# A change to a kernel

A Trainium2 kernel in raw Bass. Each change is traced through the code before it is run; then its result is given, and at the end why.

## The inputs

From the reference program:

~~~python
kernel_name = 'mk_xattn_ffn_d1_seqx_r4_dea7b6'
~~~

The reference program's inputs, by name, type and shape:

~~~text
x: float32 [4, 512, 256]
ctx_1024: float32 [4, 1024, 256]
L0_xattn_gamma_x: float32 [256]
L0_xattn_beta_x: float32 [256]
L0_xattn_gamma_l: float32 [256]
L0_xattn_beta_l: float32 [256]
L0_xattn_Wq: float32 [256, 512]
L0_xattn_Wkv: float32 [256, 1024]
L0_xattn_Wo: float32 [512, 256]
L0_ffn_w_gate: float32 [768, 256]
L0_ffn_w_up: float32 [768, 256]
L0_ffn_w_down: float32 [256, 768]
~~~

## The kernel

This version passes the check below. Parts that the changes do not touch are left out, as marked.

~~~python
from contextlib import ExitStack
import concourse.bass as bass
from concourse import mybir
F32 = mybir.dt.float32
F32R = mybir.dt.float32r
ALU = mybir.AluOpType
ACT = mybir.ActivationFunctionType
AX = mybir.AxisListType
B, NQ, NC, D = 4, 512, 1024, 256
H, HD = 8, 64
INNER = H * HD
NK = NC + NQ
QT = NQ // 128
KT = NK // 128
PAIRS = H // 2
DK = D // 128
FF = 768
BLK = 32
EPS = 1e-5
SCALE = float(HD) ** -0.5
KC = KT // QT
MAGIC = 1.5 * 2.0 ** 23
QMAX = 32767.0
NT = B * NQ // 128
TOK = B * NQ
OT = FF // 128
NW = OT * D
def slot_jobs(l, last):
    p, fin = l // 2 + 1, (l - 3) // 2
    if l in (6, 7):
        s = ([[("WO", 1, 1), ("LN", 0, 0)], [("LN", 0, 1), ("LN", 1, 0)], [("Q", p, 0), ("LN", 1, 1)], [("K", p, 0), ("LN", 2, 0)]]
             if l == 6 else
             [[("LN", 2, 1), ("K", p, 2)], [("K", p, 1), ("V", p, 0)], [("RB", fin, 0), ("VT", p, 0)], [("V", p, 1), ("WO", fin, 0)]])
    elif l % 2 == 0:
        s = [[("WO", fin, 1), ("K", p, 0)], [("Q", p, 0)], [("K", p, 1)], [("V", p, 0)]]
        if l in (0, 8):
            s = [[("WO", 2 if l == 8 else -1, 1), ("K", p, 0)], [("VT", p - 1, 1), ("V", p - 1, 2)],
                 [("VT", p - 1, 2), ("Q", p, 0)], [("K", p, 1), ("V", p, 0)]]
    else:
        s = [[("VT", p, 0), ("K", p, 2)], [("V", p, 1), ("RB", fin, 0)], [("VT", p, 1), ("V", p, 2)], [("VT", p, 2), ("WO", fin, 0)]]
    s = [list(x) for x in s]
    behind = [[], [], [], []]
    if l == 9:
        behind[3] = [("WO", fin, 1)]
    def kept(k):
        if k[0] in ("RB", "WO"):
            return k[1] >= 0
        return not last or (k[0] != "LN" and k[1] < PAIRS)
    weights = {(6, 3): [(0, 0), (0, 1)], (7, 0): [(0, 2), (0, 3)], (7, 1): [(1, 0), (1, 1)], (7, 2): [(1, 2)],
               (7, 3): [(1, 3)], (8, 0): [(2, 0)], (8, 1): [(2, 1), (2, 2)], (8, 2): [(2, 3)]} if last else {}
    return [([k for k in s[qt] if kept(k)] + [("WT", i, j) for i, j in weights.get((l, qt), [])], behind[qt])
            for qt in range(QT)]
FIRST_JOBS = [("LN", 0, 0), ("LN", 0, 1), ("LN", 1, 0), ("LN", 1, 1), ("Q", 0, 0), ("LN", 2, 0), ("LN", 2, 1),
              ("K", 0, 0), ("K", 0, 1), ("K", 0, 2), ("V", 0, 0), ("VT", 0, 0), ("V", 0, 1)]
V_WEIGHTS = {(0, 1): 1, (1, 3): 2, (3, 3): 3, (5, 3): 4, (8, 1): 5, (9, 3): 6}
W_SCALE = {(6, 0): 0, (6, 2): 1, (7, 1): 2}
W_ROUND = {(6, 1): 0, (6, 3): 1, (7, 2): 2}
TOKEN_STATS = {(8, 2): 0, (8, 3): 1, (9, 0): 2}
def count_jobs(ls, last):
    return sum(len(k) for l in ls for s in slot_jobs(l, last) for k in s)
JOBS_BEFORE = len(FIRST_JOBS) + count_jobs(range(0, 2), False)
JOBS_BATCH = count_jobs(range(2, 10), False)
assert JOBS_BEFORE % 2 == 0 and JOBS_BATCH % 2 == 0
def shared_memory(nc, st):
    def sb(name, shape, dt=F32):
        return st.enter_context(nc.sbuf_tensor(name, shape, dt))
    return (sb("wgh", [128, DK * 2 * FF], F32R), sb("wgl", [128, DK * 2 * FF], F32R),
            sb("wdh", [128, OT * D], F32R), sb("wdl", [128, 4 * NQ], F32R),
            sb("xs", [128, QT * NK]), sb("fb", [128, NQ]), sb("ident", [128, 128]))
class TokenStats:
    def __init__(self, small):
        at = 6 * (NW // BLK)
        def take(n):
            nonlocal at
            at += n
            return small[:, at - n:at]
        self.stat = take(NT * 6).rearrange("p (t s) -> p t s", s=6)
        self.mv = take(NT * 2).rearrange("p (t s) -> p t s", s=2)
        self.ve, self.rstd = take(NT), take(NT)
        self.ends = take(2 * NT)
    def gather(self, dve, xs, t0, t1, link):
        rows = xs[:, t0 * D:t1 * D].rearrange("p (t d) -> p t d", d=D)
        for t in range(t0, t1):
            ins = dve.bn_stats(self.stat[:, t, :], rows[:, t - t0, :])
        link(ins)
        dve.tensor_reduce(self.ends[:, t0:t1], rows, AX.X, ALU.max)
        dve.tensor_reduce(self.ends[:, NT + t0:NT + t1], rows, AX.X, ALU.min)
        for t in range(t0, t1):
            ins = dve.bn_aggr(self.mv[:, t, :], self.stat[:, t, :])
        return ins
def build_attention(nc, shared, x, ctx_in, g_x, b_x, g_l, b_l, Wq, Wkv, Wo, Wg, Wu, Wd, cos, sin, eye, x1):
    wgh, wgl, wdh, wdl, xs, fb, ident = shared
    with ExitStack() as st:
        def sb(name, shape, dt=F32):
            return st.enter_context(nc.sbuf_tensor(name, shape, dt))
        def ps(name, shape):
            return st.enter_context(nc.psum_tensor(name, shape, F32))
        def sem(name):
            return st.enter_context(nc.semaphore(name))
        xnh, xnl = (t[:, :].rearrange("p (k n) -> p k n", k=DK) for t in (wgh, wgl))
        wraw = sb("wraw", [128, DK, 3, 128])
        wh, wl = (wdh[:, i * 768:(i + 1) * 768].rearrange("p (k c n) -> p k c n", k=DK, c=3) for i in range(2))
        keys = [sb(f"keys{i}", [128, 2, NK], F32R) for i in range(2)]
        vals = [sb(f"vals{i}", [128, KT, 2, 2, HD], F32R) for i in range(2)]
        qs = [sb(f"qs{i}", [128, 2, 2, NQ], F32R) for i in range(2)]
        prob = [xs[:, :].rearrange("p (q n) -> p q n", q=QT), sb("prob1", [128, QT, NK])]
        pth = sb("pth", [128, 2, NQ], F32R)
        ptl = sb("ptl", [128, 2, NQ], F32R)
        parts = [wdl[:, i * 2 * NQ:(i + 1) * 2 * NQ].rearrange("p (t n) -> p t n", t=2) for i in range(2)]
        ktmp = sb("ktmp", [128, 3 * NQ])
        kraw, rot, kcos = (ktmp[:, i * NQ:(i + 1) * NQ] for i in range(3))
        vt = sb("vt", [128, NQ])
        oc = sb("oc", [128, NQ])
        osum = sb("osum", [128, NQ])
        oh = sb("oh", [128, NQ], F32R)
        ol = sb("ol", [128, NQ], F32R)
        woh = sb("woh", [128, PAIRS, D], F32R)
        wol = sb("wol", [128, PAIRS, D], F32R)
        xacc = sb("xacc", [128, QT, D])
        toks = sb("toks", [128, 2 * QT * D])
        tok = [toks[:, i * QT * D:(i + 1) * QT * D].rearrange("p (t d) -> p t d", d=D) for i in range(2)]
        cs = sb("cs", [128, 2 * NC])
        cos_s, sin_s = cs[:, 0:NC], cs[:, NC:2 * NC]
        fw_raw = toks[:, 0:NW]
        fw_tmp = [cs[:, 0:NW], ktmp[:, 0:NW], cs[:, 0:NW]]
        fw_scale = [[fb[:, (2 * i + a) * (NW // BLK):][:, 0:NW // BLK] for a in range(2)] for i in range(3)]
        gb = sb("gb", [128, 2, 2, DK])
        stat = sb("stat", [128, 2, 6])
        mv = sb("mv", [128, 2, QT, 2])
        lnt = sb("lnt", [128, 4, QT])
        nmax = sb("nmax", [128, 4])
        carry = sb("carry", [128, 5])
        negh, one = carry[:, 2:3], carry[:, 3:4]
        sums = sb("sums", [128, 2, QT, 2])
        S = ps("S", [128, NK])
        PT = [ps(f"PT{i}", [128, NQ]) for i in range(2)]
        O = ps("O", [128, NQ])
        J = [ps(f"J{i}", [128, NQ]) for i in range(2)]
        const_in = sem("const_in")
        wo_in = sem("wo_in")
        negh_set = sem("negh_set")
        wqk_in, wv_in = sem("wqk_in"), sem("wv_in")
        wqk_hi, wv_hi = sem("wqk_hi"), sem("wv_hi")
        wqk_done, wv_done = sem("wqk_done"), sem("wv_done")
        wo_hi, wo_done = sem("wo_hi"), sem("wo_done")
        tok_in = [sem(f"tok_in{i}") for i in range(2)]
        stat_done, mv_done = sem("stat_done"), sem("mv_done")
        ln_step, tok_done = sem("ln_step"), sem("tok_done")
        xn_hi, xn_full, xn_done = sem("xn_hi"), sem("xn_full"), sem("xn_done")
        job_ready = sem("job_ready")
        job_done = [sem(f"job_done{i}") for i in range(2)]
        part_hi = sem("part_hi")
        kraw_done, rot_done, k_step = sem("kraw_done"), sem("rot_done"), sem("k_step")
        dealt = [sem(f"dealt{i}") for i in range(2)]
        v_hi = sem("v_hi")
        s_ready, max_done, exp_done = sem("s_ready"), sem("max_done"), sem("exp_done")
        t_ready, ph_done, pl_done, pv_done = sem("t_ready"), sem("ph_done"), sem("pl_done"), sem("pv_done")
        oc_done, os_done = sem("oc_done"), sem("os_done")
        rinv_done, rb_done = sem("rinv_done"), sem("rb_done")
        oh_done, ol_done = sem("oh_done"), sem("ol_done")
        xacc_in, x1_out, xs_in = sem("xacc_in"), sem("x1_out"), sem("xs_in")
        fw_in, fw_step, fw_scales, fw_scaled = sem("fw_in"), sem("fw_step"), sem("fw_scales"), sem("fw_scaled")
        fw_rounded, fw_done, fw_hi = sem("fw_rounded"), sem("fw_done"), sem("fw_hi")
        ts_step, ts_done, ve_done = sem("ts_step"), sem("ts_done"), sem("ve_done")
        ts = TokenStats(fb)
        def wait(eng, s, value):
            if isinstance(value, int) and value <= 0:
                return
            eng.wait_ge(s, value)
        STEPS = 11
        class Jobs:
            def __init__(self):
                self.at = 0
                self.turns_b = 0
            def take(self, b):
                c = self.at
                self.at += 1
                self.bank = (c % 2)
                self.n = c + JOBS_BATCH * b if not isinstance(b, int) else c
                self.turn = c // 2 + (JOBS_BATCH // 2) * b if not isinstance(b, int) else c // 2
                return self
        def program(eng, slot, first, batch_start=None, batch_end=None):
            jobs = Jobs()
            first(jobs)
            for l in range(0, 2):
                for qt in range(QT):
                    slot(0, l, qt, False, slot_jobs(l, False)[qt], jobs)
            assert jobs.at == JOBS_BEFORE
            with eng.Fori(0, B - 1) as b:
                if batch_start:
                    batch_start(b)
                for l in range(2, 10):
                    for qt in range(QT):
                        slot(b, l, qt, False, slot_jobs(l, False)[qt], jobs)
                if batch_end:
                    batch_end(b, jobs)
            jobs.at = JOBS_BEFORE + JOBS_BATCH * (B - 1)
            b = B - 1
            if batch_start:
                batch_start(b)
            for l in range(2, 10):
                for qt in range(QT):
                    slot(b, l, qt, True, slot_jobs(l, True)[qt], jobs)
            if batch_end:
                batch_end(b, jobs)
        def weight_part(part, i, j):
            if i == 2:
                return (wdh, wdl)[part][:, j * 384:(j + 1) * 384]
            return (wgh, wgl)[part][:, (j // 2 * 2 + i) * FF + j % 2 * 384:][:, 0:384]
        def lin(b, per, const):
            return b * per + const
        def has_scores(l, last):
            return not (last and l >= H)
        def has_tiles(l, last):
            return l >= 1 and not (last and l > H)
        def rotate(eng, b, p, i, j):
            n = lin(b, 4 * 2 * PAIRS, 4 * (2 * p + i))
            wait(eng, rot_done, lin(b, 64 * 2 * PAIRS, 64 * (2 * p + i + 1)))
            eng.tensor_tensor(rot, rot, sin_s[:, i * NQ:(i + 1) * NQ], ALU.mult).then_inc(k_step, 1)
            wait(eng, k_step, n + 1)
            wait(eng, job_done[j.bank], j.turn + 1)
            wait(eng, dealt[1], lin(b, 64 * 2 * PAIRS, 64 * (2 * p + i)))
            eng.tensor_tensor(parts[1][:, 0, :], kcos, rot, ALU.add).then_inc(k_step, 1)
            wait(eng, k_step, n + 2)
            eng.tensor_tensor(kcos, kcos, rot, ALU.add).then_inc(k_step, 1)
            wait(eng, k_step, n + 3)
            eng.tensor_tensor(parts[1][:, 1, :], kcos, parts[1][:, 0, :].bitcast(F32), ALU.subtract).then_inc(k_step, 1)
        block = st.enter_context(nc.Block())
        @block.sync
        def _(sp):
            def load_tok(batch, grp):
                slot = grp % 2
                src = x[bass.ds(batch * QT, QT)] if grp == 0 else \
                    ctx_in[bass.ds(batch * (NC // 128) + (grp - 1) * QT, QT)]
                sp.dma_start(tok[slot][:, :, :], src.rearrange("t p d -> p t d")).then_inc(tok_in[slot], 16)
            def load_wqk(pn, p):
                wait(sp, wqk_done, pn)
                c = p % PAIRS * 128
                sp.dma_start(wraw[:, :, 0, :], Wq.rearrange("(k p) n -> p k n", p=128)[:, :, c:c + 128]).then_inc(wqk_in, 16)
                sp.dma_start(wraw[:, :, 1, :], Wkv.rearrange("(k p) n -> p k n", p=128)[:, :, c:c + 128]).then_inc(wqk_in, 16)
            def load_wv(pn, p):
                wait(sp, wv_done, pn)
                c = INNER + p % PAIRS * 128
                sp.dma_start(wraw[:, :, 2, :], Wkv.rearrange("(k p) n -> p k n", p=128)[:, :, c:c + 128]).then_inc(wv_in, 16)
            def load_xacc(batch):
                sp.dma_start(xacc[:, :, :], x[bass.ds(batch * QT, QT)].rearrange("t p d -> p t d")).then_inc(xacc_in, 16)
            load_tok(0, 0)
            load_tok(0, 1)
            sp.dma_start(ident[:, :], eye).then_inc(const_in, 16)
            for i, (g, bt) in enumerate(((g_x, b_x), (g_l, b_l))):
                sp.dma_start(gb[:, i, 0, :], g.rearrange("(k p) -> p k", p=128), allow_slow_non_contiguous=True).then_inc(const_in, 16)
                sp.dma_start(gb[:, i, 1, :], bt.rearrange("(k p) -> p k", p=128), allow_slow_non_contiguous=True).then_inc(const_in, 16)
            load_wqk(0, 0)
            load_wv(0, 0)
            sp.dma_start(cos_s[:, :], cos).then_inc(const_in, 16)
            sp.dma_start(sin_s[:, :], sin).then_inc(const_in, 16)
            sp.dma_start(prob[0][:, 0, 0:PAIRS * D].rearrange("p (k n) -> p k n", k=PAIRS),
                         Wo.rearrange("(k p) n -> p k n", p=128)).then_inc(wo_in, 16)
            def job(b, l, last, k, j):
                kind, p, i = k
                if kind in "QK":
                    m = {("Q", 0): 0, ("K", 0): 1, ("K", 2): 2, ("K", 1): 3}[(kind, i)]
                    s = m % 2
                    if kind == "K" and i < 2:
                        wait(sp, kraw_done, lin(b, 2 * PAIRS, 2 * p + i + 1))
                        for q in range(4):
                            o = q ^ 1
                            sp.dma_start(rot[32 * q:32 * q + 32, :], kraw[32 * o:32 * o + 32, :]).then_inc(rot_done, 16)
                        wait(sp, k_step, lin(b, 4 * 2 * PAIRS, 4 * (2 * p + i + 1)))
                    else:
                        wait(sp, job_done[j.bank], j.turn + 1)
                    for h in range(2):
                        for t in range(2):
                            if kind == "Q":
                                sp.dma_start(qs[p % 2][64 * t:64 * t + 64, h, :, :].bitcast(F32),
                                             parts[s][64 * h:64 * h + 64, :, :].bitcast(F32)).then_inc(dealt[s], 16)
                            else:
                                sp.dma_start(keys[p % 2][64 * t:64 * t + 64, h, i * NQ:(i + 1) * NQ].bitcast(F32),
                                             parts[s][64 * h:64 * h + 64, t, :].bitcast(F32)).then_inc(dealt[s], 16)
                if kind == "LN" and p == 0 and i == DK - 1:
                    wait(sp, job_ready, j.n + 1)
                    nb = b + 1 if l is not None else 0
                    load_tok(nb, 2)
            def load_fw(i):
                if i:
                    wait(sp, fw_scaled, i)
                sp.dma_start(fw_raw.rearrange("p (t n) -> p t n", n=(D, D, FF)[i]),
                             (Wg, Wu, Wd)[i].rearrange("(t p) n -> p t n", p=128)).then_inc(fw_in, 16)
            def slot(b, l, qt, last, js, jobs):
# ... lines 290 to 292 left out
                if last and (l, qt) == (8, 0):
                    wait(sp, t_ready, KT * (H * b + 7))
                    for i in range(B - 1):
                        sp.dma_start(xs[:, i * QT * D:(i + 1) * QT * D].rearrange("p (t d) -> p t d", d=D),
                                     x1[i * QT:(i + 1) * QT].rearrange("t p d -> p t d")).then_inc(xs_in, 16)
                if qt == 0 and l % 2 == 1 and not (last and l // 2 + 2 >= PAIRS):
                    load_wqk(lin(b, PAIRS, l // 2 + 2), l // 2 + 2)
                if qt == 0:
                    for (head, _), pair in V_WEIGHTS.items():
                        if head == l and not (last and pair >= PAIRS):
                            load_wv(lin(b, PAIRS, pair), pair)
                for ks in js:
                    for k in ks:
                        job(b, l, last, k, jobs.take(b))
            def first(jobs):
                for k in FIRST_JOBS:
                    job(0, None, False, k, jobs.take(0))
                load_wqk(1, 1)
                load_xacc(0)
            def batch_start(b):
                if not isinstance(b, int):
                    wait(sp, s_ready, lin(b, 4 * H, 4 * 2 + 1))
                    load_tok(b + 1, 0)
                    load_tok(b + 1, 1)
                else:
                    wait(sp, s_ready, 4 * H * b + 4 * 2 + 1)
                    load_fw(0)
            def batch_end(b, jobs):
                if isinstance(b, int):
                    return
                c = jobs.at - 1
                wait(sp, job_done[c % 2], (c // 2 + 1 + (JOBS_BATCH // 2) * b) if not isinstance(b, int) else c // 2 + 1)
                wait(sp, job_done[(c - 1) % 2], ((c - 1) // 2 + 1 + (JOBS_BATCH // 2) * b) if not isinstance(b, int) else (c - 1) // 2 + 1)
                sp.dma_start(x1[bass.ds(b * QT, QT)].rearrange("t p d -> p t d"), xacc[:, :, :]).then_inc(x1_out, 16)
                sp.wait_ge(x1_out, b * 16 + 16)
                load_xacc(b + 1)
# ... lines 329 to 332 left out
        def _(pe):
            def three(out, lh, ll, rh, rl, n=DK):
                steps = [(a, c, k) for k in range(n) for a, c in ((lh, rh), (ll, rh), (lh, rl))]
                for i, (a, c, k) in enumerate(steps):
                    mm = pe.matmul(out, a(k), c(k), start=i == 0, stop=i == len(steps) - 1)
                return mm
            def job(b, l, k, j):
                kind, p, i = k
                wait(pe, job_done[j.bank], j.turn)
                out = J[j.bank]
                if kind == "LN":
                    nb = b + 1 if l is not None else 0
                    wait(pe, tok_done, nb * 3 + p + 1)
                    for t in range(QT):
                        mm = pe.transpose(out[:, t * 128:(t + 1) * 128], tok[p % 2][:, t, i * 128:(i + 1) * 128], ident[:, :])
                elif kind in "QKV":
                    pn = lin(b, PAIRS, p)
                    w = {"Q": 0, "K": 1, "V": 2}[kind]
                    wait(pe, wv_done if kind == "V" else wqk_done, pn + 1)
                    nb = b + p // PAIRS
                    grp = {"Q": 1, "K": (2, 3, 1)[i], "V": 3}[kind]
                    wait(pe, xn_done, nb * (3 * DK) + DK * grp)
                    c = NC if kind == "Q" else i * NQ
                    mm = three(out[:, :], lambda k: wh[:, k, w, :], lambda k: wl[:, k, w, :],
                               lambda k: xnh[:, k, c:c + NQ], lambda k: xnl[:, k, c:c + NQ])
                elif kind == "VT":
                    wait(pe, job_done[v_bank[0]], v_turn[0])
                    for t in range(4):
                        mm = pe.transpose(out[:, t * 128:(t + 1) * 128], vt[:, t * 128:(t + 1) * 128], ident[:, :])
                elif kind == "RB":
                    wait(pe, rb_done, lin(b, PAIRS, p + 1))
                    for t in range(QT):
                        mm = pe.transpose(out[:, t * 128:(t + 1) * 128], oc[:, t * 128:(t + 1) * 128], ident[:, :])
                elif kind == "WT":
                    wait(pe, fw_done, p + 1)
                    for t in range(3):
                        n = 3 * i + t
                        col = n % OT * D + n // OT * 128 if p < 2 else n % DK * FF + n // DK * 128
                        mm = pe.transpose(out[:, t * 128:(t + 1) * 128], fw_tmp[p][:, col:col + 128], ident[:, :])
                elif kind == "WO":
                    wait(pe, ol_done, lin(b, PAIRS, p + 1))
                    for t in range(2):
                        qt = 2 * i + t
                        mm = three(out[:, t * D:(t + 1) * D], lambda k: oh[:, qt * 128:(qt + 1) * 128],
                                   lambda k: ol[:, qt * 128:(qt + 1) * 128],
                                   lambda k: woh[:, p % PAIRS, :], lambda k: wol[:, p % PAIRS, :], 1)
                if kind == "V":
                    v_bank[0], v_turn[0] = j.bank, j.turn + 1
                mm.then_inc(job_ready, 1)
            v_bank, v_turn = [0], [0]
            def values(g, c, kt, h, par):
                wait(pe, pl_done, c + 1)
                if kt == 0:
                    wait(pe, os_done, g)
                v = vals[par][:, kt, h, :, :].rearrange("p a d -> p (a d)")
                pe.matmul(O[:, :], v, pth[:, kt % 2, :], start=kt == 0, stop=False)
                pe.matmul(O[:, :], v, ptl[:, kt % 2, :], start=False, stop=kt == KT - 1).then_inc(pv_done, 1)
            def slot(b, l, qt, last, js, jobs):
# ... lines 391 to 403 left out
                def turn(k):
                    if has_tiles(l, last):
                        kt = KC * qt + k
                        wait(pe, pl_done, lin(b, KT * H, KT * pl + kt) - 1)
                        for q in range(QT):
                            mm = pe.transpose(PT[kt % 2][:, q * 128:(q + 1) * 128],
                                              prob[pl % 2][:, q, kt * 128:(kt + 1) * 128], ident[:, :])
                        mm.then_inc(t_ready, 1)
                def weigh(k):
                    kt = KC * qt + k
                    vl, vkt = (pl, kt) if kt >= 0 else (pl - 1, KT - 1)
                    if vl >= 0 and not (last and vl >= H):
                        values(lin(b, H, vl), lin(b, KT * H, KT * vl + vkt), vkt, vl % 2, vl // 2 % 2)
                if qt == 0 and has_tiles(l, last):
# ... lines 418 to 431 left out
            def first(jobs):
                wait(pe, const_in, 16 * 7)
                for k in FIRST_JOBS:
                    job(0, None, k, jobs.take(0))
            program(pe, slot, first)
        @block.scalar
        def _(act):
            def split_wqk(pn):
                wait(act, wqk_in, 32 * (pn + 1))
                nc.scalar.activation(wh[:, :, 0:2, :], wraw[:, :, 0:2, :], ACT.Copy).then_inc(wqk_hi, 1)
            def split_wv(pn):
                wait(act, wv_in, 16 * (pn + 1))
                nc.scalar.activation(wh[:, :, 2, :], wraw[:, :, 2, :], ACT.Copy).then_inc(wv_hi, 1)
            def job(b, l, k, j):
                kind, p, i = k
                src = J[j.bank]
                if kind == "LN":
                    nb = b + 1 if l is not None else 0
                    wait(act, job_ready, j.n + 1)
                    g = 1 if p == 0 else 0
                    col = NC if p == 0 else (p - 1) * NQ
                    nc.scalar.activation(xnh[:, i, col:col + NQ], src[:, :], ACT.Identity, scale=gb[:, g, 0, i:i + 1],
                                         bias=gb[:, g, 1, i:i + 1]).then_inc(xn_hi, 1)
                elif kind == "Q" or (kind == "K" and i == 2):
                    wait(act, job_ready, j.n + 1)
                    m = 0 if kind == "Q" else 2
                    wait(act, dealt[0], lin(b, 64 * 2 * PAIRS, 64 * (2 * p + m // 2)))
                    nc.scalar.activation(parts[0][:, 0, :], src[:, :], ACT.Copy,
                                         scale=SCALE if kind == "Q" else 1.0).then_inc(part_hi, 1)
                elif kind == "K":
                    wait(act, job_ready, j.n + 1)
                    wait(act, rot_done, lin(b, 64 * 2 * PAIRS, 64 * (2 * p + i)))
                    nc.scalar.activation(kraw[:, :], src[:, :], ACT.Copy).then_inc(kraw_done, 1)
                elif kind == "V":
                    wait(act, job_ready, j.n + 1)
                    nc.scalar.activation(vt[:, :], src[:, :], ACT.Copy).then_inc(job_done[j.bank], 1)
                elif kind == "VT":
                    wait(act, job_ready, j.n + 1)
                    nc.scalar.activation(vals[p % 2][:, 4 * i:4 * i + 4, :, 0, :],
                                         src[:, :].rearrange("p (k h d) -> p k h d", k=4, h=2), ACT.Copy).then_inc(v_hi, 1)
                elif kind == "WT":
                    wait(act, job_ready, j.n + 1)
                    nc.scalar.activation(weight_part(0, p, i), src[:, 0:384], ACT.Copy).then_inc(fw_hi, 1)
                elif kind == "RB":
                    wait(act, job_done[j.bank], j.turn + 1)
                    nc.scalar.activation(oh[:, :], osum[:, :], ACT.Copy).then_inc(oh_done, 1)
            def leading(b, c, kt):
                wait(act, t_ready, c + 1)
                wait(act, pv_done, c - 1)
                nc.scalar.activation(pth[:, kt % 2, :], PT[kt % 2][:, :], ACT.Copy).then_inc(ph_done, 1)
            def slot(b, l, qt, last, js, jobs):
# ... lines 483 to 500 left out
                for kk in js[1]:
                    job(b, l, kk, jobs.take(b))
                if qt == 1 and l % 2 == 1 and not (last and l // 2 + 2 >= PAIRS):
                    split_wqk(lin(b, PAIRS, l // 2 + 2))
                if (l, qt) in V_WEIGHTS and not (last and V_WEIGHTS[l, qt] >= PAIRS):
                    split_wv(lin(b, PAIRS, V_WEIGHTS[l, qt]))
            def first(jobs):
                wait(act, const_in, 16 * 7)
                split_wqk(0)
                split_wv(0)
                wait(act, wo_in, 16)
                nc.scalar.activation(woh[:, :, :], prob[0][:, 0, 0:PAIRS * D].rearrange("p (k n) -> p k n", k=PAIRS),
                                     ACT.Copy).then_inc(wo_hi, 1)
                for k in FIRST_JOBS:
                    job(0, None, k, jobs.take(0))
                wait(act, wo_done, 1)
                wait(act, job_ready, len(FIRST_JOBS))
                split_wqk(1)
            program(act, slot, first)
        @block.vector
        def _(dve):
            def stats(batch, grp, half):
                s = grp % 2
                n = 2 * (batch * 3 + grp) + half
                turns = batch * (2 if s == 0 else 1) + (grp // 2)
                wait(dve, tok_in[s], (turns + 1) * 16)
                wait(dve, mv_done, n)
                for t in range(2):
                    mm = dve.bn_stats(stat[:, t, :], tok[s][:, 2 * half + t, :])
                mm.then_inc(stat_done, 1)
                wait(dve, stat_done, n + 1)
                dve.memset(carry[:, 0:1], 0.0)
                for t in range(2):
                    mm = dve.bn_aggr(mv[:, s, 2 * half + t, :], stat[:, t, :])
                mm.then_inc(mv_done, 1)
            def normalise(batch, grp):
                s = grp % 2
                wait(dve, ln_step, batch * STEPS + (7, 9, 11)[grp])
                wait(dve, tok_done, batch * 3 + grp)
                dve.memset(carry[:, 4:5], 0.0)
                for t in range(QT):
                    r = lnt[:, 2 if grp == 0 else 1, t:t + 1]
                    mm = dve.tensor_scalar(tok[s][:, t, :], tok[s][:, t, :], mv[:, s, t, 0:1], r, ALU.subtract, ALU.mult)
                mm.then_inc(tok_done, 1)
            def job(b, l, k, j):
                kind, p, i = k
                src = J[j.bank]
                done = job_done[j.bank]
                if kind == "LN":
                    nb = b + 1 if l is not None else 0
                    n = nb * (3 * DK) + DK * p + i
                    g = 1 if p == 0 else 0
                    wait(dve, xn_hi, n + 1)
                    wait(dve, xn_done, n - 1)
                    dve.tensor_scalar((fb, vt)[i][:, :], src[:, :], gb[:, g, 0, i:i + 1], gb[:, g, 1, i:i + 1],
                                      ALU.mult, ALU.add).then_inc(done, 1)
                elif kind == "Q":
                    wait(dve, part_hi, lin(b, 2 * PAIRS, 2 * p + 1))
                    dve.scalar_tensor_tensor(parts[0][:, 1, :], src[:, :], SCALE, parts[0][:, 0, :].bitcast(F32),
                                             ALU.mult, ALU.subtract).then_inc(done, 1)
                elif kind == "K" and i == 2:
                    wait(dve, part_hi, lin(b, 2 * PAIRS, 2 * p + 2))
                    dve.tensor_tensor(parts[0][:, 1, :], src[:, :], parts[0][:, 0, :].bitcast(F32),
                                      ALU.subtract).then_inc(done, 1)
                elif kind == "K":
                    wait(dve, kraw_done, lin(b, 2 * PAIRS, 2 * p + i + 1))
                    wait(dve, k_step, lin(b, 4 * 2 * PAIRS, 4 * (2 * p + i)))
                    dve.tensor_tensor(kcos[:, :], src[:, :], cos_s[:, i * NQ:(i + 1) * NQ], ALU.mult).then_inc(done, 1)
                    if l is None:
                        rotate(dve, b, p, i, j)
                elif kind == "VT":
                    wait(dve, v_hi, lin(b, 3 * PAIRS, 3 * p + i + 1))
                    v = vals[p % 2]
                    dve.tensor_tensor(v[:, 4 * i:4 * i + 4, :, 1, :], src[:, :].rearrange("p (k h d) -> p k h d", k=4, h=2),
                                      v[:, 4 * i:4 * i + 4, :, 0, :].bitcast(F32), ALU.subtract).then_inc(done, 1)
                elif kind == "WT":
                    wait(dve, fw_hi, 4 * p + i + 1)
                    if p == 2:
                        for s in range(2):
                            wait(dve, dealt[s], 64 * 2 * PAIRS * B)
                    dve.tensor_tensor(weight_part(1, p, i), src[:, 0:384], weight_part(0, p, i).bitcast(F32),
                                      ALU.subtract).then_inc(done, 1)
                elif kind == "RB":
                    wait(dve, job_ready, j.n + 1)
                    dve.tensor_tensor(osum[:, :], src[:, :], osum[:, :], ALU.mult).then_inc(done, 1)
                elif kind == "WO":
                    wait(dve, job_ready, j.n + 1)
                    if p == 0:
                        wait(dve, xacc_in, lin(b, 16, 16))
                    to = xacc[:, 2 * i:2 * i + 2, :]
                    if isinstance(b, int) and b == B - 1 and p == PAIRS - 1:
                        to = xs[:, (b * QT + 2 * i) * D:][:, 0:2 * D].rearrange("p (t d) -> p t d", d=D)
                    dve.tensor_tensor(to, src[:, :].rearrange("p (t d) -> p t d", t=2),
                                      xacc[:, 2 * i:2 * i + 2, :], ALU.add).then_inc(done, 1)
            def block_scales(i):
                a, r = fw_scale[i]
                wait(dve, fw_in, 16 * (i + 1))
                dve.tensor_reduce(a, fw_raw.rearrange("p (n k) -> p n k", k=BLK), AX.X, ALU.max,
                                  apply_absolute_value=True).then_inc(fw_step, 1)
                wait(dve, fw_step, 3 * i + 1)
                dve.tensor_scalar(a, a, 1.0 / 7.0, 1e-12, ALU.mult, ALU.max).then_inc(fw_step, 1)
                wait(dve, fw_step, 3 * i + 2)
                dve.reciprocal(r, a).then_inc(fw_scales, 1)
            def token_stats(i):
                wait(dve, xs_in, 16 * (B - 1))
                wait(dve, ts_done, i)
                def link(ins):
                    ins.then_inc(ts_step, 1)
                    wait(dve, ts_step, i + 1)
                    dve.memset(carry[:, 0:1], 0.0)
                ts.gather(dve, xs, QT * i, QT * (i + 1), link).then_inc(ts_done, 1)
            def round_weights(i):
                t = fw_tmp[i]
                wait(dve, fw_scaled, i + 1)
                dve.tensor_scalar(t, t, MAGIC, MAGIC, ALU.add, ALU.subtract).then_inc(fw_step, 1)
                wait(dve, fw_step, 3 * i + 3)
                dve.tensor_scalar(t, t, -8.0, 7.0, ALU.max, ALU.min).then_inc(fw_rounded, 1)
            def remainder(b, l, kt):
                wait(dve, ph_done, lin(b, KT * H, KT * (l - 1) + kt) + 1)
                dve.tensor_tensor(ptl[:, kt % 2, :], PT[kt % 2][:, :], pth[:, kt % 2, :].bitcast(F32),
                                  ALU.subtract).then_inc(pl_done, 1)
            def slot(b, l, qt, last, js, jobs):
                if has_scores(l, last):
                    t = lin(b, 4 * H, 4 * l + qt)
                    wait(dve, s_ready, t + 1)
                    dve.tensor_reduce(nmax[:, qt:qt + 1], S[:, :], AX.X, ALU.max, negate=True).then_inc(max_done, 1)
                if qt == 0 and l >= 2:
                    h = l % 2
                    wait(dve, oc_done, lin(b, H, l - 1))
                    dve.tensor_tensor(osum[64 * h:64 * h + 64, :], O[64 * h:64 * h + 64, :], oc[64 * h:64 * h + 64, :],
                                      ALU.add).then_inc(os_done, 1)
                    if h == 1:
                        wait(dve, exp_done, lin(b, 4 * H, 4 * (l - 1)))
                        dve.reciprocal(sums[:, (l - 3) // 2 % 2, :, :], sums[:, (l - 3) // 2 % 2, :, :]).then_inc(rinv_done, 1)
                if has_tiles(l, last):
                    remainder(b, l, KC * qt)
                    remainder(b, l, KC * qt + 1)
                if not last:
                    if (l, qt) in ((4, 1), (5, 2), (6, 3)):
                        normalise(b + 1, {4: 0, 5: 1, 6: 2}[l])
                    for half in range(2):
                        if (l, qt) == (3, 2 + half):
                            stats(b + 1, 0, half)
                        if (l, qt) == (4, 2 + half):
                            stats(b + 1, 1, half)
                    if (l, qt) == (6, 2):
                        stats(b + 1, 2, 1)
                if last and (l, qt) in W_SCALE:
                    block_scales(W_SCALE[l, qt])
                if last and (l, qt) in W_ROUND:
                    round_weights(W_ROUND[l, qt])
                if last and (l, qt) in TOKEN_STATS:
                    token_stats(TOKEN_STATS[l, qt])
                for kk in js[0]:
                    job(b, l, kk, jobs.take(b))
                if has_tiles(l, last):
                    remainder(b, l, KC * qt + 2)
                for kk in js[1]:
                    job(b, l, kk, jobs.take(b))
                if not last and (l, qt) == (6, 1):
                    stats(b + 1, 2, 0)
            def first(jobs):
                for grp in range(2):
                    for half in range(2):
                        stats(0, grp, half)
                for grp in range(2):
                    normalise(0, grp)
                wait(dve, const_in, 16 * 7)
                for k in FIRST_JOBS:
                    if k == ("Q", 0, 0):
                        stats(0, 2, 0)
                        stats(0, 2, 1)
                    if k == ("LN", 2, 0):
                        normalise(0, 2)
                    job(0, None, k, jobs.take(0))
            program(dve, slot, first)
        @block.gpsimd
        def _(pool):
            def carrier():
                pool.tensor_tensor(carry[:, 1:2], negh, negh, ALU.mult)
            def norm(batch, grp):
                s = grp % 2
                n0 = batch * STEPS + (0, 7, 9)[grp]
                var = mv[:, s, :, 1]
                ve, r1, w, w2, w3, r2 = (lnt[:, i, :] for i in (0, 1, 2, 3, 0, 3))
                wait(pool, mv_done, 2 * (batch * 3 + grp + 1))
                wait(pool, tok_done, batch * 3 + grp)
                carrier()
                pool.tensor_scalar(ve, var, EPS, None, ALU.add).then_inc(ln_step, 1)
                wait(pool, ln_step, n0 + 1)
                pool.tensor_tensor(r1, ve, negh.to_broadcast([128, QT]), ALU.pow).then_inc(ln_step, 1)
                wait(pool, ln_step, n0 + 2)
                if grp == 0:
                    pool.tensor_tensor(w, r1, r1, ALU.mult).then_inc(ln_step, 1)
                    wait(pool, ln_step, n0 + 3)
                    pool.tensor_tensor(w2, w, var, ALU.mult).then_inc(ln_step, 1)
                    wait(pool, ln_step, n0 + 4)
                    carrier()
                    pool.tensor_scalar(w3, w2, EPS, None, ALU.add).then_inc(ln_step, 1)
                    wait(pool, ln_step, n0 + 5)
                    pool.tensor_tensor(r2, w3, negh.to_broadcast([128, QT]), ALU.pow).then_inc(ln_step, 1)
                    wait(pool, ln_step, n0 + 6)
                    pool.tensor_tensor(w, r1, r2, ALU.mult).then_inc(ln_step, 1)
                wait(pool, ln_step, n0 + (7 if grp == 0 else 2))
            def split_wqk(pn):
                wait(pool, wqk_hi, pn + 1)
                pool.tensor_tensor(wl[:, :, 0:2, :], wraw[:, :, 0:2, :], wh[:, :, 0:2, :].bitcast(F32), ALU.subtract).then_inc(wqk_done, 1)
            def split_wv(pn):
                wait(pool, wv_hi, pn + 1)
                pool.tensor_tensor(wl[:, :, 2, :], wraw[:, :, 2, :], wh[:, :, 2, :].bitcast(F32), ALU.subtract).then_inc(wv_done, 1)
            def job(b, l, k, j):
                kind, p, i = k
                if kind == "LN":
                    nb = b + 1 if l is not None else 0
                    col = NC if p == 0 else (p - 1) * NQ
                    wait(pool, job_done[j.bank], j.turn + 1)
                    pool.tensor_tensor(xnl[:, i, col:col + NQ], (fb, vt)[i][:, :], xnh[:, i, col:col + NQ].bitcast(F32),
                                       ALU.subtract).then_inc(xn_done, 1)
                elif kind == "K" and i < 2:
                    if l is not None:
                        rotate(pool, b, p, i, j)
                elif kind == "RB":
                    wait(pool, oh_done, lin(b, PAIRS, p + 1))
                    pool.tensor_tensor(ol[:, :], osum[:, :], oh[:, :].bitcast(F32), ALU.subtract).then_inc(ol_done, 1)
            def over_blocks(out, a, i, which):
                pool.tensor_tensor(out.rearrange("p (n k) -> p n k", k=BLK), a.rearrange("p (n k) -> p n k", k=BLK),
                                   fw_scale[i][which].unsqueeze(2).to_broadcast([128, NW // BLK, BLK]),
                                   ALU.mult).then_inc((fw_done, fw_scaled)[which], 1)
            def slot(b, l, qt, last, js, jobs):
                if qt == 0 and l >= 2 and l % 2 == 1:
                    wait(pool, os_done, lin(b, H, l - 1))
                    wait(pool, rinv_done, lin(b, PAIRS, (l - 1) // 2))
                    spread = sums[:, (l - 3) // 2 % 2, :, :].rearrange("p q h -> p (q h)").unsqueeze(2).to_broadcast([128, 2 * QT, HD])
                    pool.tensor_tensor(oc[:, :].rearrange("p (a d) -> p a d", d=HD), spread,
                                       one.unsqueeze(2).to_broadcast([128, 2 * QT, HD]), ALU.mult).then_inc(rb_done, 1)
                for ks in js:
                    for k in ks:
                        job(b, l, k, jobs.take(b))
                if qt == 1 and l % 2 == 1 and not (last and l // 2 + 2 >= PAIRS):
                    split_wqk(lin(b, PAIRS, l // 2 + 2))
                if (l, qt) in V_WEIGHTS and not (last and V_WEIGHTS[l, qt] >= PAIRS):
                    split_wv(lin(b, PAIRS, V_WEIGHTS[l, qt]))
                if last and (l, qt) == (9, 1):
                    n = QT * (B - 1)
                    wait(pool, ts_done, B - 1)
                    carrier()
                    pool.tensor_scalar(ts.ve[:, 0:n], ts.mv[:, 0:n, 1], EPS, None, ALU.add).then_inc(ve_done, 1)
                    wait(pool, ve_done, 1)
                    pool.tensor_tensor(ts.rstd[:, 0:n], ts.ve[:, 0:n], negh.to_broadcast([128, n]), ALU.pow)
                if last and (l, qt) in W_SCALE:
                    i = W_SCALE[l, qt]
                    wait(pool, fw_scales, i + 1)
                    if i == 2:
                        wait(pool, fw_hi, 4)
                    over_blocks(fw_tmp[i], fw_raw, i, 1)
                if last and (l, qt) in W_ROUND:
                    i = W_ROUND[l, qt]
                    wait(pool, fw_rounded, i + 1)
                    over_blocks(fw_tmp[i], fw_tmp[i], i, 0)
                if not last:
                    if (l, qt) == (3, 3):
                        norm(b + 1, 0)
                    if (l, qt) == (4, 3):
                        norm(b + 1, 1)
                    if (l, qt) == (6, 2):
                        norm(b + 1, 2)
            def first(jobs):
                pool.memset(one, 1.0)
                pool.memset(negh, -0.5).then_inc(negh_set, 1)
                wait(pool, negh_set, 1)
                norm(0, 0)
                norm(0, 1)
                split_wqk(0)
                for k in FIRST_JOBS:
                    if k == ("Q", 0, 0):
                        norm(0, 2)
                    if k == ("K", 0, 0):
                        split_wv(0)
                        wait(pool, wo_hi, 1)
                        pool.tensor_tensor(wol[:, :, :], prob[0][:, 0, 0:PAIRS * D].rearrange("p (k n) -> p k n", k=PAIRS),
                                           woh[:, :, :].bitcast(F32), ALU.subtract).then_inc(wo_done, 1)
                    job(0, None, k, jobs.take(0))
                split_wqk(1)
            program(pool, slot, first)
def build_ffn(nc, shared, out):
    wgh, wgl, wdh, wdl, shared_xs, fb, ident = shared
    with ExitStack() as st:
        def sb(name, shape, dt=F32):
            return st.enter_context(nc.sbuf_tensor("f_" + name, shape, dt))
        def sem(name):
            return st.enter_context(nc.semaphore("f_" + name))
        xs = shared_xs[:, 0:NT * D].rearrange("p (t d) -> p t d", d=D)
        U = sb("U", [128, OT * TOK])
        G = sb("G", [128, OT * TOK])
        yt = [shared_xs[:, NT * D:NT * D + TOK], sb("yt1", [128, TOK])[:, :]]
        yh = sb("yh", [128, DK * TOK], F32R)
        yl = sb("yl", [128, DK * TOK], F32R)
        ones = sb("ones", [1, 128])
        negh = sb("negh", [128, QT])
        ts = TokenStats(fb)
        mv, ve, rstd = ts.mv, ts.ve, ts.rstd
        yends = sb("yends", [128, 2 * NT])
        pmax = sb("pmax", [128, 4])
        part = sb("part", [128, 6, 24])
        one = sb("one", [1, 8])
        sc = sb("sc", [128, 8])
        rs = sb("rs", [128, 8])
        tmp = sb("tmp", [128, 8])
        magic = sb("magic", [128, 2])
        bank = [st.enter_context(nc.psum_tensor(f"f_bank{i}", [128, 512], F32)) for i in range(6)]
        mrow = st.enter_context(nc.psum_tensor("f_mrow", [128, 512], F32))
        mcol = st.enter_context(nc.psum_tensor("f_mcol", [128, 512], F32))
        chain = sem("chain")
        var_done, rstd_step, cst = sem("var_done"), sem("rstd_step"), sem("cst")
        y_done = sem("y_done")
        job_ready = sem("job_ready")
        full = [sem(f"full{i}") for i in range(6)]
        yt_done = sem("yt_done")
        yq_done = sem("yq_done")
        pmax_done, mrow_done, one_done, mcol_done, sc_done = (sem(n) for n in ("pmax_done", "mrow_done", "one_done", "mcol_done", "sc_done"))
        gu_done = sem("gu_done")
        ym_done, gm_done, gq_done = sem("ym_done"), sem("gm_done"), sem("gq_done")
        sig_done, sm_done, sq_done = sem("sig_done"), sem("sm_done"), sem("sq_done")
        gs_done = [sem(f"gs_done{i}") for i in range(2)]
        gsm_done, gsi_done, og_done = sem("gsm_done"), sem("gsi_done"), sem("og_done")
        ui_done, ua_done = sem("ui_done"), sem("ua_done")
        uq_done, o_done, oq_done, oparts_done = sem("uq_done"), sem("o_done"), sem("oq_done"), sem("oparts_done")
        res_done, out_done = sem("res_done"), sem("out_done")
        Y = G[:, 0:NT * D]
        YT_J = [("YT", i) for i in range(DK * TOK // 512)]
        GU_J = [("GU", g, o, n) for g in range(2) for o in range(OT) for n in range(TOK // 512)]
        DN_J = [("DN", i) for i in range(TOK // 256)]
        ALL = YT_J + GU_J + DN_J
        index = {k: n for n, k in enumerate(ALL)}
        def bank_of(k):
            return index[k] % 6
        def turn_of(k):
            return index[k] // 6
        Y_, GATE, UP, GS, OO = range(5)
        ACT_GATES, POOL_PRODUCTS, POOL_UPS, ACT_UPS, POOL_LAST = (1, 2, 4), (0, 1, 2, 3), (5, 1, 3), (4,), (5, 4, 3)
        DVE_UPS = (0, 2)
        ROUND_UPS = (5, 1, 3, 4)
        LAST = (5, 1, 4, 2, 3)
        block = st.enter_context(nc.Block())
        @block.sync
        def _(sp):
            for i in range(len(DN_J)):
                sp.wait_ge(res_done, i + 1)
                sp.dma_start(out[2 * i:2 * i + 2].rearrange("t p d -> p t d"), xs[:, 2 * i:2 * i + 2, :]).then_inc(out_done, 16)
            sp.wait_ge(out_done, 16 * len(DN_J))
        @block.tensor
        def _(pe):
            def largest(i):
                pe.wait_ge(pmax_done, i + 1)
                pe.transpose(mrow[0:1, 0:128], pmax[:, 0:1], ident[:, :]).then_inc(mrow_done, 1)
                pe.wait_ge(one_done, i + 1)
                pe.matmul(mcol[:, 0:1], ones[0:1, :], one[0:1, 0:1], start=True, stop=True).then_inc(mcol_done, 1)
            def free(k):
                if k[0] == "DN" and k[1] >= 6:
                    pe.wait_ge(res_done, k[1] - 5)
                elif turn_of(k):
                    pe.wait_ge(full[bank_of(k)], turn_of(k))
                return bank[bank_of(k)]
# ... lines 864 to 902 left out
            def evacuate(k):
                _, g, ot, n = k
                act.wait_ge(job_ready, index[k] + 1)
                if k == ("GU", 0, 0, 0):
                    act.wait_ge(yt_done, 1)
                nc.scalar.activation((G, U)[g][:, ot * TOK + n * 512:][:, 0:512], bank[bank_of(k)][:, :], ACT.Copy).then_inc(full[bank_of(k)], 1)
            def rounded(v, scale):
                return nc.scalar.activation(v, v, ACT.Identity, scale=scale, bias=magic[:, 0:1])
# ... lines 911 to 940 left out
            def integers(v):
                return nc.scalar.activation(v, v, ACT.Identity, bias=magic[:, 1:2])
# ... lines 943 to 985 left out
        def _(dve):
            steps = [0]
            def link(ins):
                ins.then_inc(chain, 1)
                steps[0] += 1
                dve.wait_ge(chain, steps[0])
# ... lines 992 to 1038 left out
            def chunk_max(k):
                _, g, ot, n = k
                dve.wait_ge(full[bank_of(k)], turn_of(k) + 1)
                return dve.tensor_reduce(part[:, 1 + g, ot * 4 + n:ot * 4 + n + 1], (G, U)[g][:, ot * TOK + n * 512:][:, 0:512],
                                         AX.X, ALU.max, apply_absolute_value=True)
# ... lines 1044 to 1049 left out
            def gate_product(o):
                g = G[:, o * TOK:(o + 1) * TOK]
                sg = yt[o % 2][:, :]
                dve.wait_ge(sm_done, o + 1)
                dve.tensor_scalar(sg, sg, MAGIC + 65535.0, MAGIC, ALU.min, ALU.subtract).then_inc(sq_done, 1)
                if o not in POOL_PRODUCTS:
                    dve.wait_ge(sq_done, o + 1)
                    dve.tensor_tensor(g, g, sg, ALU.mult).then_inc(gs_done[o % 2], 1)
            def product_max(o):
                dve.wait_ge(gs_done[o % 2], o // 2 + 1)
                return dve.tensor_reduce(part[:, 3, o:o + 1], G[:, o * TOK:(o + 1) * TOK], AX.X, ALU.max, apply_absolute_value=True)
# ... lines 1061 to 1081 left out
            def up_integers(o):
                u = U[:, o * TOK:(o + 1) * TOK]
                link(dve.tensor_scalar(u, u, rs[:, UP:UP + 1], MAGIC, ALU.mult, ALU.add))
                link(dve.tensor_scalar(u, u, MAGIC, None, ALU.subtract))
# ... lines 1086 to 1101 left out
            def residual(k):
                i = k[1]
                dve.wait_ge(job_ready, index[k] + 1)
                xv = xs[:, 2 * i:2 * i + 2, :]
                dve.scalar_tensor_tensor(xv, bank[bank_of(k)][:, :].rearrange("p (t d) -> p t d", t=2), sc[:, OO:OO + 1], xv,
                                         ALU.mult, ALU.add).then_inc(res_done, 1)
# ... lines 1108 to 1118 left out
_INS = ["x", "ctx_1024", "L0_xattn_gamma_x", "L0_xattn_beta_x", "L0_xattn_gamma_l", "L0_xattn_beta_l",
        "L0_xattn_Wq", "L0_xattn_Wkv", "L0_xattn_Wo", "L0_ffn_w_gate", "L0_ffn_w_up", "L0_ffn_w_down"]
def kernel(**inputs):
# ... lines 1122 to 1129 left out
    arrays["in_cos"] = np.tile(np.cos(theta), (4, 1)).astype(np.float32)
    arrays["in_sin"] = np.concatenate([-np.sin(theta), np.sin(theta)] * 2, 0).astype(np.float32)
    arrays["in_eye"] = np.eye(128, dtype=np.float32)
    ap = {n: nc.dram_tensor(n, a.shape, F32, kind="ExternalInput").ap() for n, a in arrays.items()}
    out = nc.dram_tensor("out", (B, NQ, D), F32, kind="ExternalOutput").ap()
    x1 = nc.dram_tensor("x1", (NT, 128, D), F32, kind="Internal").ap()
    a = [ap[f"in_{n}"] for n in _INS]
    def tiles(t):
        return t.rearrange("b (t p) d -> (b t) p d", p=128)
# ... lines 1139 to 1145 left out
~~~

## The check

Each version is built for the chip and then run in the instruction-level simulator with its race detector on. The run must end, and the outputs must be finite and agree with the reference within bounds. A version can fail by a data race, a semaphore race, a deadlock, NaN or inf, wrong values, a read of memory that it has not written, or a refusal by the build. The simulator fills memory that was never written with NaN and refuses most reads of bytes that still belong to an earlier tile.

## Change 1, to the kernel above

~~~diff
--- before.py
+++ after.py
@@ -28,9 +28,9 @@
 def slot_jobs(l, last):
     p, fin = l // 2 + 1, (l - 3) // 2
     if l in (6, 7):
-        s = ([[("WO", 1, 1), ("LN", 0, 0)], [("LN", 0, 1), ("LN", 1, 0)], [("Q", p, 0), ("LN", 1, 1)], [("K", p, 0), ("LN", 2, 0)]]
+        s = ([[("LN", 0, 0), ("LN", 0, 1)], [("LN", 1, 0), ("LN", 1, 1)], [("K", p, 0), ("LN", 2, 0)], [("Q", p, 0), ("LN", 2, 1)]]
              if l == 6 else
-             [[("LN", 2, 1), ("K", p, 2)], [("K", p, 1), ("V", p, 0)], [("RB", fin, 0), ("VT", p, 0)], [("V", p, 1), ("WO", fin, 0)]])
+             [[("V", p, 0), ("WO", 1, 1)], [("K", p, 1), ("RB", fin, 0)], [("K", p, 2), ("VT", p, 0)], [("WO", fin, 0), ("V", p, 1)]])
     elif l % 2 == 0:
         s = [[("WO", fin, 1), ("K", p, 0)], [("Q", p, 0)], [("K", p, 1)], [("V", p, 0)]]
         if l in (0, 8):
@@ -636,15 +636,13 @@
                     remainder(b, l, KC * qt)
                     remainder(b, l, KC * qt + 1)
                 if not last:
-                    if (l, qt) in ((4, 1), (5, 2), (6, 3)):
+                    if (l, qt) in ((4, 1), (5, 2), (6, 2)):
                         normalise(b + 1, {4: 0, 5: 1, 6: 2}[l])
                     for half in range(2):
                         if (l, qt) == (3, 2 + half):
                             stats(b + 1, 0, half)
                         if (l, qt) == (4, 2 + half):
                             stats(b + 1, 1, half)
-                    if (l, qt) == (6, 2):
-                        stats(b + 1, 2, 1)
                 if last and (l, qt) in W_SCALE:
                     block_scales(W_SCALE[l, qt])
                 if last and (l, qt) in W_ROUND:
@@ -659,6 +657,7 @@
                     job(b, l, kk, jobs.take(b))
                 if not last and (l, qt) == (6, 1):
                     stats(b + 1, 2, 0)
+                    stats(b + 1, 2, 1)
             def first(jobs):
                 for grp in range(2):
                     for half in range(2):
@@ -762,7 +761,7 @@
                         norm(b + 1, 0)
                     if (l, qt) == (4, 3):
                         norm(b + 1, 1)
-                    if (l, qt) == (6, 2):
+                    if (l, qt) == (6, 1):
                         norm(b + 1, 2)
             def first(jobs):
                 pool.memset(one, 1.0)
~~~

### Trace

1. The hunks, in order.
 - `slot_jobs`, l=6: now `LN00,LN01 | LN10,LN11 | K(p,0),LN20 | Q(p,0),LN21`, touching xnh/xnl, fb/vt, parts, J banks. l=7: now `V0,WO(1,1) | K1,RB | K2,VT0 | WO(fin,0),V1`, touching wh/wl, vt, oh/ol, J banks, dealt.
 - DVE `slot`: `normalise(b+1, 2)` moves from (6,3) to (6,2). `stats(b+1,2,1)` leaves (6,2) and joins half 0 at the end of (6,1). These touch tok[0], stat, mv, lnt, mv_done, tok_done.
 - Pool: `norm(b+1, 2)` moves from (6,2) to (6,1), touching lnt and ln_step.

2. Job counts: l=6 and l=7 still hold 8 each, so JOBS_BATCH stays even. In the last batch l=6 drops LN, Q and K with p=4, and l=7 keeps WO(1,1), RB and WO(2,0). The kept total is unchanged.

3. Does the new stats/norm chain lock? SP loads group 2 after `wait(sp, job_ready, j.n + 1)` of LN01, now in (6,0). DVE runs LN10 and LN11 and then stats, giving mv_done 2*(3*nb+3). Pool finishes its LN jobs at (6,1), whose job_done precedes those stats on DVE, and then runs norm, which ends at ln_step 11*nb+11. DVE normalise at (6,2) waits for exactly that, and tok_done 3*nb+3 feeds LN20. tok_done 3*nb+2 came at (5,2). No cycle appears.

4. Are the LN outputs ready for their readers? K0 at (6,2) needs xn_done 6*nb+4, which LN11 at (6,1) supplies. Q needs 6*nb+2. V0 at (7,0) and K1 need 6*nb+6, from LN21 at (6,3). Old xnh columns were last read by V(3,2) at (5,2); PE issues LN00 later, MATMULs complete in program order per the Trainium skill's TensorE page, and ACT writes xnh only after LN's job_ready. That holds.

5. Does swapping Q and K0 break dealing? m maps Q and K2 to parts[0], and K0 and K1 to parts[1]. Q still precedes K2 and K0 precedes K1, so part_hi 2p+1, 2p+2 and the `dealt` thresholds keep their sense.

6. Is vt or oh clobbered? vt: LN21 is read by Pool before xn_done 6*nb+6, which V0's matmul awaits; VT0 follows at (7,2) and V1 at (7,3). oh: WO(1,1) is ahead of RB on PE. RB's DVE waits job_ready, and ACT's oh copy waits for RB's job_done, so the WO matmuls have ended. rb_done is raised at (7,0), before RB at (7,1).

7. Do the weights survive until K2? On ACT, `if qt == 1 and l % 2 == 1 ...: split_wqk(lin(b, PAIRS, l // 2 + 2))` at (7,1) loads pair number 5 (b=0) into `wh[:, :, 0:2, :]`, and Pool rewrites `wl[:, :, 0:2, :]` in the same slot. Formerly K2 sat at (7,0) and K1 at (7,1), both before that. Now K(4,2) sits at (7,2) and reads `wh[:, k, 1, :]` and `wl[:, k, 1, :]` meant for pair 4.

8. Does a wait stop the split? SP's load at (7,0) waits only wqk_done 5, long reached. ACT's split waits `wqk_in, 32 * (pn + 1)`; Pool's waits `wqk_hi, pn + 1`. Earlier (7,1) work on these engines covers K1 and RB, which precede K2 on PE. Neither printed wait depends on K2's job_ready.

9. Does a wait hold K2 until after the split? PE waits `wqk_done, pn + 1` = 5, already true. The job_done turn for its bank is K1's. Pool's split is signalled as wqk_done 6, which K(5,0) at (8,0) is the first to await. Pool's other signals before that, such as ol_done for RB, come before the split. So the printed lines leave PE's read of wl and Pool's write unordered both ways. For wh, ACT's later leading copies may place the write before K2 through ph_done and pl_done; the PE and ACT slot bodies are partly left out, so that is undecided.

10. The condition `last and l // 2 + 2 >= PAIRS` skips this only in the last batch, so b=0 already meets it. Either order is bad: pair 5's weights would also make keys for pair 4 wrong.

11. Weighing: the wl conflict between Pool's split at (7,1) and the K2 matmuls at (7,2) is unordered on every schedule, and comes ahead of any comparison of outputs. Wrong values are the second consequence. The forecast is a data race on the wqk part of wl (possibly wh too).

Verdict before the run: it fails with a data race (chance of passing: 4 in 100).

### Result

The version failed with a data race.

~~~text
RaceCondition: Single-core race (core 0)
READ(wdh) without proper synchronization with prior op WRITE(wdh) which is Activation instruction #185, but this READ is only synchronized with Activation instructions through #184.
Prior Instruction I-4612 : ACT Activation wait:S[wqk_in]>=R[Activation_tmp_4609] out=[dt.float32r@wdh_set:[[1536, 128], [384, 2], [1, 256]]] in=[dt.float32@wraw_set:[[768, 128], [384, 2], [1, 256]], 0, 1, 0] func=ActivationFunctionType.Copy  update:S[wqk_hi]++1
Current Instruction I-2118 :  PE Matmult wait:S[xn_done]>=R[PE_tmp_1939] out=[dt.float32@J1_set:[[512, 128], [1, 512]]] in=[dt.float32r@wgh_set+1024:[[3072, 128], [1, 512]], dt.float32r@wdh_set+128:[[1536, 128], [1, 128]]] start_tensor_calc=True stop_tensor_calc=False tile_size=(128, 128) tile_position=(0, 0) 
~~~

## Trying a fix

Steps 7 and 9 found it. The message names their `wh` half: ACT #185 is `split_wqk`'s Copy; `wgh_set+1024` and `wdh_set+128` are K2's first `xnh` and `wh` operands. Delaying only l=7's split to (7,2) keeps the new job order.

~~~diff
--- before.py
+++ after.py
@@ -501,5 +501,5 @@
                 for kk in js[1]:
                     job(b, l, kk, jobs.take(b))
-                if qt == 1 and l % 2 == 1 and not (last and l // 2 + 2 >= PAIRS):
+                if qt == (2 if l == 7 else 1) and l % 2 == 1 and not (last and l // 2 + 2 >= PAIRS):
                     split_wqk(lin(b, PAIRS, l // 2 + 2))
                 if (l, qt) in V_WEIGHTS and not (last and V_WEIGHTS[l, qt] >= PAIRS):
@@ -736,5 +736,5 @@
                     for k in ks:
                         job(b, l, k, jobs.take(b))
-                if qt == 1 and l % 2 == 1 and not (last and l // 2 + 2 >= PAIRS):
+                if qt == (2 if l == 7 else 1) and l % 2 == 1 and not (last and l // 2 + 2 >= PAIRS):
                     split_wqk(lin(b, PAIRS, l // 2 + 2))
                 if (l, qt) in V_WEIGHTS and not (last and V_WEIGHTS[l, qt] >= PAIRS):
~~~

ACT's K2 job waits for K2's `job_ready`, likely ahead of the split in the slot, so `wh` is rewritten after the reads. Pool follows through `wqk_hi`, which covers `wl`. The split still precedes K(5,0) at (8,0), and no semaphore count changes. The remaining risk is a second fault of the new order in the left-out slot bodies, such as a `dealt` wait; the printed waits show none. Chance of passing: 82 in 100.

The patched version passed the check.

The patched version passed, so the race is gone and no second fault showed; it was not run on a chip. The patch cures the fault: the whole job order of change 1 stays, and the split gives up one slot of lead before K(5,0). That ACT runs K2 ahead of the split rests on left-out lines: ACT's `js[0]` jobs lie in lines 483 to 500, since the printed end of its `slot` runs only `js[1]` and then the splits. Neither hunk ran alone; Pool's wait for `wqk_hi` would hold its split behind ACT's anyway.

## Why change 1 failed

The rule, from the message and the code, is that one engine's read must be synchronised with another engine's write to the same bytes, whichever of the two is meant to come first. Before the change ACT waited for K1's `job_ready`, which PE raises after K2, ahead of the split. The Trainium skill's architecture page calls unsynchronised access by parallel engines a real hazard, so a chip could use pair 5's weights for pair 4's keys (not run).

The trace in hindsight. The forecast of a data race was right. Steps 7 to 9 decided it.

Step 10 is false: "Either order is bad". If K2 reads before the split, it uses pair 4's weights and its values are right; only the later order spoils them.

Step 11 ranked `wl` first ("possibly wh too"); the pair reported is ACT's write of `wh`. Step 9 left `wh` undecided on left-out ACT and PE slot lines; the result settles that no wait ordered that read after the write. Pool's write of `wl` was not reported. The patched version has neither conflict, since ACT's split now follows its K2 job, which waits for K2's `job_ready`, and Pool's split waits for `wqk_hi`, raised by ACT's split.

To carry over. When jobs are moved between slots, check each fixed-slot buffer refill against the last reader of the old contents on another engine: the refilling engine must have waited, directly or through other engines, for a signal that shows that read complete. Likewise, the first reader of the new contents must have waited for the refill.
